# A change to a kernel

A Trainium2 kernel in raw Bass. Each change is traced through the code before it is run; then its result is given, and at the end why.

## The inputs

The reference program's inputs, by name, type and shape:

~~~text
x: float32 [8, 112, 512]
ctx_2048: float32 [8, 375, 512]
L0_xattn_q_w: float32 [512, 512]
L0_xattn_q_b: float32 [512]
L0_xattn_k_w: float32 [512, 512]
L0_xattn_k_b: float32 [512]
L0_xattn_v_w: float32 [512, 512]
L0_xattn_v_b: float32 [512]
L0_xattn_k_img_w: float32 [512, 512]
L0_xattn_k_img_b: float32 [512]
L0_xattn_v_img_w: float32 [512, 512]
L0_xattn_v_img_b: float32 [512]
L0_xattn_o_w: float32 [512, 512]
L0_xattn_o_b: float32 [512]
L0_xattn_norm_q_w: float32 [512]
L0_xattn_norm_k_w: float32 [512]
L0_xattn_norm_k_img_w: float32 [512]
L0_ffn_W1: float32 [8, 512, 1024]
L0_ffn_b1: float32 [8, 1024]
L0_ffn_W2: float32 [8, 1024, 1024]
L0_ffn_b2: float32 [8, 1024]
L0_ffn_W3: float32 [8, 1024, 512]
L0_ffn_b3: float32 [8, 512]
L0_ffn_Wg: float32 [512, 8]
L0_ffn_bg: float32 [8]
~~~

## The kernel

This version passes the check below. Parts that the changes do not touch are left out, as marked.

~~~python
from contextlib import ExitStack
import concourse.bass as bass
from concourse import mybir
F32 = mybir.dt.float32
F32R = mybir.dt.float32r
U32 = mybir.dt.uint32
I32 = mybir.dt.int32
ALU = mybir.AluOpType
ACT = mybir.ActivationFunctionType
AX = mybir.AxisListType
P = 128
B, L, D = 8, 112, 512
NC = D // P
NH, HD = 16, 32
IMG, KEYS = 257, 375
TXT = KEYS - IMG
IMGE = IMG + 1
KT = 3
TAIL = KEYS - 2 * P
TOK = L + KEYS
E, H = 8, 1024
T = B * L
BLOCK = 256
MAX_BLOCKS = (2 * T - E) // BLOCK + E
PIECE = 2048
PIECES = 8
LN_EPS, RMS_EPS = 1e-5, 1e-6
WQ, WKI, WK, WVI, WV, WO = range(6)
V_QB, V_KB, V_KIB, V_VB, V_VIB, V_NQ, V_NK, V_NKI = range(8)
# ... lines 30 to 41 left out
FIRST, LAST, DONE = 0, B - 1, B
def tile_use(name, b):
# ... lines 44 to 47 left out
    elif isinstance(b, int) and b == FIRST:
        g = len(SLOT) - 2 + before_o
    elif isinstance(b, int) and b >= LAST:
        g = 15 * LAST + 12 + {"v2": 0, "o": b - LAST + 1}[name]
# ... lines 52 to 58 stand in the diff
def cross_attention_moe(nc, x, ctxT, ctx_last, wT, vecs, o_b, wg, bg, experts, b12, b3, out):
    with ExitStack() as ctx:
        def sb(name, shape, dt=F32):
            return ctx.enter_context(nc.sbuf_tensor(name, shape, dt))
# ... lines 63 to 66 left out
        slots_d = nc.dram_tensor("slots_d", ((MAX_BLOCKS + 1) * BLOCK, D), F32).ap()
        x1_d = nc.dram_tensor("x1_d", (B, L, D), F32).ap()
        vlast_d = nc.dram_tensor("vlast_d", (B, D), F32).ap()
        w2 = sb("w2", [P, 12 * PIECE], F32R)
        c2 = sb("c2", [P, 3000], F32R)
        scr = sb("scr", [P, 14768])
        xn2 = sb("xn2", [P, B, D])
        xb, xn, xr, x1 = sb("xb", [P, D]), sb("xn", [P, D]), sb("xr", [P, D]), sb("x1", [P, D])
# ... lines 75 to 77 left out
        ident, ones = sb("ident", [P, P]), sb("ones", [P, P])
        upper, iota = sb("upper", [P, P]), sb("iota", [P, P])
        vec = sb("vec", [P, 8, NC])
        vbias, nq = sb("vbias", [P, NC]), sb("nq", [P, NC])
        obr = sb("obr", [P, D])
        wgs, bgr = sb("wgs", [P, NC, E]), sb("bgr", [P, E])
# ... lines 84 to 86 left out
        st2, mv2, ve2, rs2 = sb("st2", [P, 6]), sb("mv2", [P, 2]), sb("ve2", [P, 1]), sb("rs2", [P, 1])
        msb, rr = sb("msb", [P, 4]), sb("rr", [P, 4])
        nmax, sums, rsum = sb("nmax", [P, 4, 2]), sb("sums", [P, 4, 2]), sb("rsum", [P, 4, 2])
        xlT = sb("xlT", [P, NC, B])
        xl2 = sb("xl2", [P, 2, NC, B], F32R)
        vlast = x1[0:B, :]
        off = [0]
# ... lines 94 to 101 stand in the diff
        sqf = sq.rearrange("p c k -> p (c k)")
        ssum = sqf[:, 0:512]
        diag = sqf[:, 2 * TOK:2 * TOK + 512]
# ... lines 105 to 139 stand in the diff
        hL = [w2[:, (9 + 2 * i) * PIECE:(10 + 2 * i) * PIECE].rearrange("p (c n) -> p c n", c=8) for i in range(2)]
# ... lines 141 to 147 stand in the diff
        pvb = psum("pvb", [P, 512])
        hid = [tiles[:, 0, :], tiles[:, 1, :], tiles[:, 2, :], pvb[:, :]]
        xTb = scores
        yb = ptb
        S = {n: sem(n) for n in (
            "vec_in", "small_in", "aggr", "rows_done", "held", "experts_over", "wh_done", "wl_done", "xl_in", "xlh", "xll", "consts", "zeroed", "zero_stored",
            "vbias_done", "nq_done", "vlast_mm", "vlast_sb", "vlast_out",
            "x_in", "c_in", "ch_done", "cl_done", "xr_in", "xr_ob", "ln1_stats", "ln1_mv", "ln1_var", "ln1_rstd", "xn_done",
            "ln2_stats", "ln2_mv", "ln2_var", "ln2_rstd", "xn2_done", "xh_done", "xl_done",
# ... lines 157 to 163 stand in the diff
        tile_free = [sem(f"tile_free{i}") for i in range(3)]
        wraw_in = [sem(f"wraw_in{i}") for i in range(2)]
        raw_in = [sem(f"raw_in{i}") for i in range(4)]
        fin_in = [sem(f"fin_in{i}") for i in range(4)]
        x1_in = [sem(f"x1_in{i}") for i in range(4)]
        out_done = [sem(f"out_done{i}") for i in range(4)]
        def taken(eng, name, b):
            bank, cnt = tile_use(name, b)
            eng.wait_ge(tile_free[bank], cnt + 1)
# ... lines 173 to 181 left out
        fixed = lambda b, v: isinstance(b, int) and b == v
        has_prep = lambda b: not (fixed(b, LAST) or fixed(b, DONE))
        has_tail = lambda b: not (fixed(b, -1) or fixed(b, FIRST))
        has_heads = lambda b: not (fixed(b, -1) or fixed(b, DONE))
# ... lines 186 to 190 left out
        def _(sp):
# ... lines 192 to 202 left out
            def body(b, p):
                if has_prep(b):
                    if not isinstance(b, int) or b < LAST - 1:
                        sp.wait_ge(S["ch_done"], 2 * (b + 2))
                        sp.wait_ge(S["cl_done"], 2 * (b + 2))
                        sp.dma_start(cr, ctxT[bass.ds(b + 2, 1)].rearrange("a p c k -> (a p) c k")).then_inc(S["c_in"], 16)
                        sp.wait_ge(S["xn_done"], b + 2)
                        sp.dma_start(xb[0:L, :], x[bass.ds(b + 2, 1)].rearrange("a p d -> (a p) d")).then_inc(S["x_in"], 16)
                if fixed(b, -1):
                    sp.wait_ge(S["zeroed"], 1)
                    zero = xn2[:, :, :].rearrange("p b d -> p (b d)")
                    rows = slots_d.shape[0] // P
                    flat = slots_d.rearrange("(p r) d -> p (r d)", r=rows)
                    for r in range(0, rows, B):
                        n = min(B, rows - r) * D
                        sp.dma_start(flat[:, r * D:r * D + n], zero[:, 0:n]).then_inc(S["zero_stored"], 16)
                    sp.wait_ge(S["vlast_sb"], 1)
                    sp.dma_start(vlast_d, vlast).then_inc(S["vlast_out"], 16)
# ... lines 221 to 231 stand in the diff
            with sp.Fori(0, (B - 2) // 2 - 1) as i:
                body(2 * i + 1, 1)
                body(2 * i + 2, 0)
            body(LAST - 2, 1)
# ... lines 236 to 250 stand in the diff
                    e = sp.value_load(ebi[0:1, bass.ds(j + 1, 1)], min_val=0, max_val=E - 1)
                    sp.wait_ge(S["xT_ready"], j + 1)
                    sp.dma_start(xs, slots_d[bass.ds((j + 1) * BLOCK, BLOCK), :].rearrange("(t p) d -> p t d", p=P)).then_inc(S["xs_in"], 16)
                    for pc in range(PIECES):
                        sp.wait_ge(S["eh_done"], PIECES * j + pc + 5)
                        sp.wait_ge(S["el_done"], PIECES * j + pc + 5)
                        sp.dma_start(raw[pc % 4], experts[bass.ds(e, 1), pc].rearrange("a p n -> (a p) n")).then_inc(raw_in[pc % 4], 16)
                    sp.wait_ge(S["y_sb"], j + 1)
                    sp.dma_start(slots_d[bass.ds(j * BLOCK, BLOCK), :].rearrange("(t p) d -> p t d", p=P), ys).then_inc(S["y_out"], 16)
                    sp.wait_ge(S["y_out"], 16 * (j + 1))
                    sp.sem_inc(S["held"], 1)
            for slot in range(4):
                sp.wait_ge(raw_in[slot], 16 * 2 * (used + 1))
# ... lines 264 to 283 left out
        def _(pool):
# ... lines 285 to 296 left out
            def rstd(b_count, mv, ve, rs, tag):
                pool.wait_ge(S[tag + "_mv"], b_count)
                pool.tensor_tensor(ve[0:L, :], mv[0:L, 1:2], lneps[0:L, :], ALU.add).then_inc(S[tag + "_var"], 1)
                pool.wait_ge(S[tag + "_var"], b_count)
                pool.tensor_tensor(rs[0:L, :], ve[0:L, :], mhalf[0:L, 0:1], ALU.pow).then_inc(S[tag + "_rstd"], 1)
            def head_queries(b, p, c):
                pool.wait_ge(S["q_done"], b + 1)
                if not (fixed(b, 0) and c < 2):
                    pool.wait_ge(S["s_ready"], NH * b + 4 * (c - 1))
                pool.tensor_tensor(qz[:, c % 2, :, :], qn[:, p, c:c + 1, :].to_broadcast([P, 4, L]),
                                   rows_of[:, :].unsqueeze(2).to_broadcast([P, 4, L]), ALU.mult).then_inc(S["qz_done"], 1)
            def body(b, p):
                if has_heads(b):
                    head_queries(b, p, 1)
# ... lines 311 to 320 stand in the diff
                if has_heads(b):
                    head_queries(b, p, 3)
                if has_prep(b):
                    n = b + 1
                    pool.wait_ge(S["squares"], (NC + 2) * (n + 1))
                    pool.tensor_tensor(sq[:, 0:2, :], sq[:, 0:2, :], sq[:, 2:4, :], ALU.add).then_inc(S["sum_a"], 1)
                    pool.wait_ge(S["sum_a"], n + 1)
                    pool.tensor_tensor(sq[:, 0, :], sq[:, 0, :], sq[:, 1, :], ALU.add).then_inc(S["sum_b"], 1)
                    taken(pool, "ms", b)
                    pool.tensor_tensor(rr[:, :], msb[:, :], mhalf[:, :], ALU.pow).then_inc(S["r_done"], 1)
                    pool.wait_ge(S["r_done"], n + 1)
                    if fixed(b, -1):
                        pool.wait_ge(S["nq_done"], 3)
# ... lines 334 to 341 stand in the diff
                    pool.indirect_dma_start(
                        out=slots_d, out_offset=bass.IndirectOffsetOnAxis(ap=slotu[0:L, c, b:b + 1], axis=0),
                        in_=xn2[0:L, b, :], in_offset=None).then_inc(S["scattered"], 16)
            pool.wait_ge(S["experts_over"], 1)
            for b in range(B):
                if b >= 4:
                    pool.wait_ge(S["fin_b"], b - 3)
                for c in range(2):
                    pool.indirect_dma_start(
                        out=fin[b % 4][1 + c][0:L, :], out_offset=None, in_=slots_d,
                        in_offset=bass.IndirectOffsetOnAxis(ap=slotu[0:L, c, b:b + 1], axis=0)).then_inc(fin_in[b % 4], 16)
        @block.scalar
        def _(act):
            def split_weights(i):
                act.wait_ge(wraw_in[i % 2], 16 * (i // 2 + 1))
                act.activation(wH(ORDER[i]), raw_w[i % 2], ACT.Copy).then_inc(S["wh_done"], 1)
# ... lines 358 to 362 left out
            act.activation(xl2[:, 0, :, :], xlT[:, :, :], ACT.Copy).then_inc(S["xlh"], 1)
            def stage(name, b, p):
# ... lines 365 to 367 left out
                bank, cnt = tile_use(name, b)
                if name == "xT":
                    act.wait_ge(tile_ready[bank], cnt + 1)
                    act.activation(xs2[:, 0, :, :], tiles[:, bank, 0:NC * L].rearrange("p (c q) -> p c q", c=NC),
                                   ACT.Copy).then_inc(S["xh_done"], 1)
                if name in ("v0", "v1", "v2"):
# ... lines 374 to 380 stand in the diff
                if name in ("qt", "kt"):
                    rows = L if name == "qt" else TXT
                    act.wait_ge(tile_ready[bank], cnt + 1)
                    act.activation(xn[0:rows, :], tiles[0:rows, bank, :], ACT.Copy).then_inc(tile_free[bank], 1)
# ... lines 385 to 394 stand in the diff
                act.activation(probs[0:L, s, 0:IMG], scores[0:L, h % 2, 0:IMG], ACT.Exp,
                               bias=nmax[0:L, s, 0:1], accum_out=sums[0:L, s, 0:1])
                act.activation(probs[0:L, s, IMG:KEYS], scores[0:L, h % 2, IMG:KEYS], ACT.Exp,
                               bias=nmax[0:L, s, 1:2], accum_out=sums[0:L, s, 1:2]).then_inc(S["exp_done"], 1)
            def take_transposed(b, h):
                act.wait_ge(S["t_ready"], NH * b + h + 1)
                if not (fixed(b, 0) and h < 8):
                    act.wait_ge(S["pv_ready"], NC * b + h // 4 - 1)
                act.activation(probT[:, h % 8, :, :], ptb[:, h % 2, 0:KT * L].rearrange("p (t q) -> p t q", t=KT),
                               ACT.Copy).then_inc(S["pt_done"], 1)
# ... lines 405 to 410 stand in the diff
                        split_ctx(act, b + 2, 0)
                    if fixed(b, -1) and h in WEIGHTS_AT:
                        split_weights(WEIGHTS_AT[h])
                    if h == 2 and has_tail(b):
# ... lines 415 to 422 left out
                    if h in (6, 10, 14) and has_heads(b):
                        take_attended(b, (h - 6) // 4)
                    for name in STAGE_AT[h]:
                        if has(name, b):
# ... lines 427 to 457 stand in the diff
            with act.Fori(0, MAX_BLOCKS) as j:
                with act.If(j < used):
                    e = act.value_load(ebi[0:1, bass.ds(j, 1)], min_val=0, max_val=E - 1)
                    for pc in range(PIECES):
                        if pc < 6:
# ... lines 463 to 468 left out
                        if pc < 6:
                            act.wait_ge(S["hid_ready"], 16 * j + CHUNKS[pc][-1] + 1)
                        else:
                            act.wait_ge(S["y_piece"], 2 * j + pc - 5)
# ... lines 473 to 476 left out
        def _(dve):
# ... lines 478 to 489 left out
                dve.tensor_tensor(cL[:, :, PARTS[i]], cr[:, :, PARTS[i]], cH[:, :, PARTS[i]].bitcast(F32), ALU.subtract).then_inc(S["cl_done"], 1)
# ... lines 491 to 495 left out
            def ln_apply(count, dst, src, mv, rs, tag, done):
                dve.wait_ge(S[tag + "_rstd"], count)
                dve.tensor_scalar(dst, src[0:L, :], mv[0:L, 0:1], rs[0:L, 0:1], ALU.subtract, ALU.mult).then_inc(S[done], 1)
            def split_weights(i):
                dve.wait_ge(S["wh_done"], i + 1)
                dve.tensor_tensor(wL(ORDER[i]), raw_w[i % 2], wH(ORDER[i]).bitcast(F32), ALU.subtract).then_inc(S["wl_done"], 1)
# ... lines 502 to 504 left out
            dve.wait_ge(S["x_in"], 16)
            ln_stats(1, xb, st1, mv1, "ln1")
            split_weights(1)
            ln_apply(1, xn[0:L, :], xb, mv1, rs1, "ln1", "xn_done")
# ... lines 509 to 515 stand in the diff
            def stage(name, b, p):
                n = b + 1
                bank, cnt = tile_use(name, b)
                tile = tiles[:, bank, :]
                if name in ("v0", "v1", "v2", "qt", "kt"):
                    return
                if name == "o":
                    dve.wait_ge(tile_ready[bank], cnt + 1)
                    dve.wait_ge(S["xr_ob"], b)
                    dve.tensor_tensor(x1[0:L, :], tile[0:L, :], xr[0:L, :], ALU.add).then_inc(tile_free[bank], 1)
                    return
                if name == "rb":
                    dve.wait_ge(tile_ready[bank], cnt + 1)
# ... lines 529 to 534 left out
                if name == "xT":
                    dve.wait_ge(S["xh_done"], n + 1)
                    dve.tensor_tensor(xs2[:, 1, :, :], tile[:, 0:NC * L].rearrange("p (c q) -> p c q", c=NC),
                                      xs2[:, 0, :, :].bitcast(F32), ALU.subtract).then_inc(tile_free[bank], 1)
                    return
                dve.wait_ge(tile_ready[bank], cnt + 1)
                if name == "q":
                    dve.tensor_tensor(qn[:, 1 - p, :, :], tile[:, 0:NC * L].rearrange("p (c q) -> p c q", c=NC),
                                      vec[:, V_QB, :].unsqueeze(2).to_broadcast([P, NC, L]), ALU.add).then_inc(tile_free[bank], 1)
# ... lines 544 to 554 stand in the diff
                dve.tensor_reduce(nmax[0:L, h % 4, 1:2], scores[0:L, h % 2, IMG:KEYS], AX.X, ALU.max, negate=True).then_inc(S["max_done"], 1)
            def normalise(b, h):
                s = h % 4
                dve.wait_ge(S["exp_done"], NH * b + h + 1)
                dve.reciprocal(rsum[0:L, s, :], sums[0:L, s, :]).then_inc(S["rsum_done"], 1)
                dve.wait_ge(S["rsum_done"], NH * b + h + 1)
                dve.tensor_scalar(probs[0:L, s, 0:IMG], probs[0:L, s, 0:IMG], rsum[0:L, s, 0:1], None, ALU.mult)
                dve.tensor_scalar(probs[0:L, s, IMG:KEYS], probs[0:L, s, IMG:KEYS], rsum[0:L, s, 1:2], None,
                                  ALU.mult).then_inc(S["p_ready"], 1)
            def attended_low(b, g):
# ... lines 565 to 570 stand in the diff
                        split_weights(WEIGHTS_AT[h])
                    if fixed(b, -1) and h == 15:
                        dve.wait_ge(S["wl_done"], 6)
                        dve.memset(probs[:, :, KEYS:KT * P], 0.0)
                    if has_heads(b):
# ... lines 576 to 583 left out
                    if h in KEYS_AT and (has_prep if h == 15 else has_heads)(b):
                        c, step = KEYS_AT[h]
                        bank = tile_use("rb", b + step)[0]
                        normalise_keys(tiles[:, bank, :], p if step else 1 - p, c)
                        if c == NC - 1:
                            dve.wait_ge(S["k_done"], NC * (b + 1))
                            dve.sem_inc(tile_free[bank], 1)
# ... lines 591 to 597 left out
                    if h == 3 and has_prep(b) and not fixed(b, -1):
                        ln_apply(b + 2, xn[0:L, :], xb, mv1, rs1, "ln1", "xn_done")
                    if h == 5 and has_tail(b):
                        dve.wait_ge(tile_free[tile_use("o", b)[0]], tile_use("o", b)[1] + 1)
                        ln_stats(b, x1, st2, mv2, "ln2")
# ... lines 603 to 617 stand in the diff
                steps[0] += 1
                ins.then_inc(S["route"], 1)
# ... lines 620 to 629 stand in the diff
            after(dve.tensor_reduce(sm[0:L, :], ex[0:L], AX.X, ALU.add))
            after(dve.reciprocal(rc[0:L, :], sm[0:L, :]))
            after(dve.tensor_tensor(gw[0:L], ex[0:L], bc(rc[0:L, :].unsqueeze(2), full), ALU.mult))
            for b in range(B):
                last = dve.max(top[0:L, b, :], gw[0:L, b, :])
# ... lines 635 to 637 left out
            after(last)
            after(dve.tensor_copy(tif[0:L], topi[0:L, :, :]))
            dve.tensor_copy(topw[0:L, 0, :], top[0:L, :, 0])
            dve.tensor_copy(topw[0:L, 1, :], top[0:L, :, 1])
            number = bc(iota[0:L, 0:E].unsqueeze(1), full)
# ... lines 643 to 684 stand in the diff
            with dve.Fori(0, MAX_BLOCKS) as j:
                with dve.If(j < used):
                    e = dve.value_load(ebi[0:1, bass.ds(j, 1)], min_val=0, max_val=E - 1)
                    for pc in range(PIECES):
                        if pc < 6:
                            for m in CHUNKS[pc]:
# ... lines 691 to 694 left out
                                dve.tensor_tensor(hL[lay][:, c, :], gel[:, m % 4, :], hH[lay][:, c, :].bitcast(F32),
                                                  ALU.subtract).then_inc(S["hl_done"], 1)
# ... lines 697 to 709 left out
        def _(pe):
# ... lines 711 to 714 left out
            def stage(name, lo, hi, b, p):
                n = b + 1
                bank, cnt = tile_use(name, b)
# ... lines 718 to 720 left out
                if name in ("xT", "q", "kx"):
# ... lines 722 to 725 left out
                    rows = TXT if name == "kx" else L
                    for c in range(NC):
                        mm = pe.transpose(tile[:, c * rows:(c + 1) * rows], xn[0:rows, c * P:(c + 1) * P], ident[0:rows, 0:rows])
                elif name in ("qt", "kt"):
# ... lines 730 to 732 left out
                    rows = L if name == "qt" else TXT
                    for c in range(lo, hi):
# ... lines 735 to 740 left out
                        mm = pe.matmul(tile[0:rows, :], vl, wh[:, c, :], start=False, stop=(c == NC - 1))
                elif name[0] == "k":
# ... lines 743 to 746 left out
                    for c in range(lo, hi):
                        mm = three(tile[:, 0:IMGE], wh[:, c, o * P:(o + 1) * P], wl[:, c, o * P:(o + 1) * P],
                                   cH[:, c, 0:IMGE], cL[:, c, 0:IMGE], c == 0, c == NC - 1)
                elif name[0] == "v":
                    t = int(name[1])
                    rows = P if t < 2 else TAIL
                    wh, wl = wv(WVI if t < 2 else WV)
                    for c in range(lo, hi):
# ... lines 755 to 757 left out
                        mm = pe.matmul(tile[0:rows, :], cl, wh[:, c, :], start=False, stop=(c == NC - 1))
                elif name == "ms":
                    pe.wait_ge(S["sum_b"], n + 1)
                    for t in range(4):
                        mm = pe.matmul(tile[:, t:t + 1], ssum[:, t * P:(t + 1) * P], ones[:, 0:1], start=True, stop=True)
                elif name == "rb":
                    pe.wait_ge(S["diag_done"], n + 1)
                    mm = pe.matmul(tile[:, :], ones[:, :], diag, start=True, stop=True)
                elif name == "o":
                    if lo == 0:
                        pe.wait_ge(S["al_done"], NC * b)
                    wh, wl = wv(WO)
                    for c in range(lo, hi):
                        pe.matmul(tile[0:L, :], a2[:, 0, c, :], wh[:, c, :], start=(c == 0), stop=False)
                        pe.matmul(tile[0:L, :], a2[:, 0, c, :], wl[:, c, :], start=False, stop=False)
                        mm = pe.matmul(tile[0:L, :], a2[:, 1, c, :], wh[:, c, :], start=False, stop=(c == NC - 1))
                if hi == GROUPS[name]:
                    mm.then_inc(tile_ready[bank], 1)
            def score(b, p, h):
                if h % 4 == 0:
                    pe.wait_ge(S["qz_done"], NC * b + h // 4 + 1)
# ... lines 779 to 785 stand in the diff
                    pe.wait_ge(S["pt_done"], NH * b + h - 1)
                for t in range(KT):
                    mm = pe.transpose(ptb[:, h % 2, t * L:(t + 1) * L], probs[0:L, h % 4, t * P:(t + 1) * P], ident[0:L, 0:L])
                mm.then_inc(S["t_ready"], 1)
            def attend(b, p, g):
                pe.wait_ge(S["pt_done"], NH * b + 4 * g + 4)
# ... lines 792 to 802 stand in the diff
                if fixed(b, -1):
                    pe.wait_ge(S["nq_done"], 3)
                    pe.wait_ge(S["wl_done"], 1)
                for h in range(NH):
                    if has_heads(b):
# ... lines 808 to 815 left out
                    if h in (6, 10, 14) and has_heads(b):
                        attend(b, p, (h - 6) // 4)
                    for name, lo, hi in FILL[h]:
                        if has(name, b):
# ... lines 820 to 825 stand in the diff
                    wh, wl = wv(WVI)
                    for c in range(NC):
                        pe.matmul(pvb[0:B, :], xl2[:, 0, c, :], wh[:, c, :], start=(c == 0), stop=False)
                        pe.matmul(pvb[0:B, :], xl2[:, 0, c, :], wl[:, c, :], start=False, stop=False)
                        mm = pe.matmul(pvb[0:B, :], xl2[:, 1, c, :], wh[:, c, :], start=False, stop=(c == NC - 1))
# ... lines 831 to 858 stand in the diff
                pe.wait_ge(S["xTl_done"], j)
                for c in range(NC):
                    for t in range(2):
                        mm = pe.transpose(xTb[:, c // 2, (c % 2) * BLOCK + t * P:(c % 2) * BLOCK + (t + 1) * P],
                                          xs[:, t, c * P:(c + 1) * P], ident[:, :])
                mm.then_inc(S["xT_ready"], 1)
            turn(0)
            used = pe.value_load(ebi[0:1, MAX_BLOCKS + 1:MAX_BLOCKS + 2], min_val=1, max_val=MAX_BLOCKS)
            with pe.Fori(0, MAX_BLOCKS) as j:
                with pe.If(j < used):
                    pe.wait_ge(S["xTl_done"], j + 1)
                    for pc in range(PIECES):
                        pe.wait_ge(S["el_done"], PIECES * j + pc + 1)
                        slot = pc % 4
                        if pc < 6:
# ... lines 874 to 877 left out
                            for i in range(per):
                                m = 4 * pc + i if pc < 2 else 8 + 2 * (pc - 2) + i
                                pe.wait_ge(S["gel_done"], 16 * j + m + 1)
                                for c in range(K):
                                    if pc == 2 and i == 0:
                                        pe.wait_ge(S["hl_done"], 16 * j + c + 5)
                                    mm = three(hid[m % 4][:, 0:BLOCK], wh[:, c, i * P:(i + 1) * P], wl[:, c, i * P:(i + 1) * P],
                                               vh[:, c, :], vl[:, c, :], c == 0, c == K - 1)
                                mm.then_inc(S["hid_ready"], 1)
                        else:
# ... lines 888 to 891 left out
                            for i in range(4):
                                f = 4 * (pc - 6) + i
                                pe.wait_ge(S["hl_done"], 16 * j + 8 + f + 5)
                                for t in range(2):
# ... lines 896 to 898 left out
                                    mm = pe.matmul(yb[:, t, :], h_lo, wh[:, i, :], start=False, stop=(f == 7))
# ... lines 900 to 940 left out
~~~

## The check

Each version is built for the chip and then run in the instruction-level simulator with its race detector on. The run must end, and the outputs must be finite and agree with the reference within bounds. A version can fail by a data race, a semaphore race, a deadlock, NaN or inf, wrong values, a read of memory that it has not written, or a refusal by the build. The simulator fills memory that was never written with NaN and refuses most reads of bytes that still belong to an earlier tile.

## Change 1, to the kernel above

~~~diff
--- before.py
+++ after.py
@@ -52,7 +52,7 @@
     else:
         return i % 3, 5 * b + 4 + i // 3
     return g % 3, g // 3
-AFTER = 15 * LAST + 15
+FULL = -(-T // BLOCK)
 PARTS = (slice(0, 2 * P), slice(2 * P, KEYS))
 ROWS = (MAX_BLOCKS + 1) * BLOCK // P
 ZERO_STORES = -(-ROWS // B)
@@ -94,8 +94,11 @@
         def part(n):
             off[0] += n
             return scr[:, off[0] - n:off[0]]
-        kn = part(2 * NC * KEYS).rearrange("p (b c k) -> p b c k", b=2, c=NC)
-        vn = part(2 * KT * D).rearrange("p (b t d) -> p b t d", b=2, t=KT)
+        kn, vn = [None, None], [None, None]
+        for i in (1, 0):
+            even_at = off[0]
+            kn[i] = part(NC * KEYS).rearrange("p (c k) -> p c k", c=NC)
+            vn[i] = part(KT * D).rearrange("p (t d) -> p t d", t=KT)
         cr = part(NC * KEYS).rearrange("p (c k) -> p c k", c=NC)
         sq = part(NC * TOK).rearrange("p (c k) -> p c k", c=NC)
         qz = part(2 * 4 * L).rearrange("p (c j q) -> p c j q", c=2, j=4)
@@ -105,35 +108,39 @@
         probs_at = off[0]
         probs = part(4 * KT * P).rearrange("p (s k) -> p s k", s=4)
         probT = part(8 * KT * L).rearrange("p (s t q) -> p s t q", s=8, t=KT)
+        lg = part(64).rearrange("p (b e) -> p b e", b=B)
         assert off[0] <= 14768
+        xt = xr[:, 0:NC * L].rearrange("p (c q) -> p c q", c=NC)
         raw_w = [scr[:, probs_at + i * PIECE:probs_at + (i + 1) * PIECE] for i in range(2)]
         wH = lambda m: w2[:, 2 * m * PIECE:(2 * m + 1) * PIECE]
         wL = lambda m: w2[:, (2 * m + 1) * PIECE:(2 * m + 2) * PIECE]
         wv = lambda m: (wH(m).rearrange("p (c o) -> p c o", c=NC), wL(m).rearrange("p (c o) -> p c o", c=NC))
         cH = c2[:, 0:1500].rearrange("p (c k) -> p c k", c=NC)
         cL = c2[:, 1500:3000].rearrange("p (c k) -> p c k", c=NC)
-        lg, ex, gw = (scr[:, 64 * i:64 * i + 64].rearrange("p (b e) -> p b e", b=B) for i in range(3))
+        ex, gw = (scr[:, 64 * i:64 * i + 64].rearrange("p (b e) -> p b e", b=B) for i in range(1, 3))
         mx, sm, rc = (scr[:, 192 + 8 * i:200 + 8 * i] for i in range(3))
         top = scr[:, 256:320].rearrange("p (b e) -> p b e", b=B)
         tif, sel1, sel2, msk, slotm, tmp1, tmp2 = (
             scr[:, 320 + 64 * i:384 + 64 * i].rearrange("p (b e) -> p b e", b=B) for i in range(7))
-        pre = scr[:, 768:840].rearrange("p (b e) -> p b e", b=B + 1)
+        notbelow = scr[:, 768:768 + E * E].rearrange("p (a b) -> p a b", a=E)
+        upto = scr[:, 1056:1056 + E * E].rearrange("p (a b) -> p a b", a=E)
+        begun = scr[:, 1120:1120 + E * FULL].rearrange("p (a b) -> p a b", a=E)
+        multiples, count = scr[:, 1200:1200 + FULL], scr[:, 1208:1208 + E]
         nblk, ends, base = scr[:, 840:848], scr[:, 848:856], scr[:, 856:864]
         slotf = scr[:, 864:880].rearrange("p (c b) -> p c b", c=2)
         cmpb = scr[:, 896:896 + 16 * E].rearrange("p (j e) -> p j e", e=E)
         ebf = scr[:, 1024:1040]
-        xt = scr[:, 1056:1056 + 2 * NC * L].rearrange("p (s c q) -> p s c q", s=2, c=NC)
         topi = sb("topi", [P, B, E], U32)
         slotu = sb("slotu", [P, 2, B], U32)
         topw = sb("topw", [P, 2, B])
         rows_of = sb("rows_of", [P, 4])
         ebi = sb("ebi", [1, 16], I32)
-        off[0] = 2048
+        off[0] = even_at
         raw = [part(PIECE) for _ in range(4)]
         xs = part(2 * D).rearrange("p (t d) -> p t d", t=2)
         ys = part(2 * D).rearrange("p (t d) -> p t d", t=2)
         gel = part(4 * BLOCK).rearrange("p (s n) -> p s n", s=4)
-        assert off[0] <= 14768
+        assert even_at + 3 * PIECE <= probs_at - 2 * 4 * L and off[0] <= 14768 - 128
         EH = [w2[:, i * PIECE:(i + 1) * PIECE] for i in range(4)]
         EL = [w2[:, (4 + i) * PIECE:(5 + i) * PIECE] for i in range(4)]
         hH = [w2[:, (8 + 2 * i) * PIECE:(9 + 2 * i) * PIECE].rearrange("p (c n) -> p c n", c=8) for i in range(2)]
@@ -141,7 +148,7 @@
         xTH = c2[:, 0:1024].rearrange("p (c n) -> p c n", c=NC)
         xTL = c2[:, 1024:2048].rearrange("p (c n) -> p c n", c=NC)
         b3s = xn2
-        fin = [[scr[:, 2048 + (3 * s + i) * D:2048 + (3 * s + i + 1) * D] for i in range(3)] for s in range(4)]
+        fin = [[scr[:, even_at + (3 * s + i) * D:even_at + (3 * s + i + 1) * D] for i in range(3)] for s in range(4)]
         tiles = psum("tiles", [P, 3, 512])
         scores = psum("scores", [P, 2, 512])
         ptb = psum("ptb", [P, 2, 512])
@@ -157,7 +164,7 @@
             "squares", "sum_a", "sum_b", "r_done", "diag_done", "q_done", "k_done", "qz_done",
             "vrow_in", "s_ready", "max_done", "exp_done", "rsum_done", "p_ready", "t_ready", "pt_done",
             "pv_ready", "ah_done", "al_done", "x1_stored",
-            "xt_done", "gate_ready", "route", "g_exp", "rank_ready", "slots_done", "scattered", "b3_in",
+            "xg_done", "gate_in", "lg_done", "xt_done", "gate_ready", "route", "g_exp", "rank_ready", "slotu_done", "slots_done", "scattered", "b3_in",
             "eh_done", "el_done", "y_piece", "hid_ready", "gel_done", "hh_done", "hl_done",
             "xs_in", "xT_ready", "xTh_done", "xTl_done", "y_sb", "y_out", "fin_a", "fin_b")}
         tile_ready = [sem(f"tile_ready{i}") for i in range(3)]
@@ -221,11 +228,19 @@
                     sp.wait_ge(S["vlast_out"], 16)
                 if has_heads(b):
                     taken(sp, "v2", b)
-                    sp.dma_start(vn[0:1, p, KT - 1, :], vlast_d[bass.ds(b, 1), :]).then_inc(S["vrow_in"], 16)
+                    sp.dma_start(vn[p][0:1, KT - 1, :], vlast_d[bass.ds(b, 1), :]).then_inc(S["vrow_in"], 16)
                 if has_tail(b):
                     taken(sp, "o", b)
                     sp.dma_start(x1_d[bass.ds(b - 1, 1)].rearrange("a p d -> (a p) d"), x1[0:L, :]).then_inc(S["x1_stored"], 16)
+                if fixed(b, LAST):
+                    sp.wait_ge(S["pv_ready"], NC * LAST)
+                    sp.wait_ge(S["cl_done"], 2 * B)
+                    sp.wait_ge(S["k_done"], NC * B)
+                    for pc in range(3):
+                        sp.dma_start(raw[pc], experts[0, pc]).then_inc(raw_in[pc], 16)
                 if has_heads(b):
+                    if has_tail(b):
+                        sp.wait_ge(S["gate_ready"], b)
                     sp.dma_start(xr[0:L, :], x[bass.ds(b, 1)].rearrange("a p d -> (a p) d")).then_inc(S["xr_in"], 16)
             body(-1, 1)
             body(FIRST, 0)
@@ -236,15 +251,15 @@
             body(LAST - 1, 0)
             body(LAST, 1)
             body(DONE, 0)
-            sp.wait_ge(S["scattered"], 16 * 2 * B)
-            sp.dma_start(b3s[:, :, :].rearrange("p e d -> p (e d)"), b3.rearrange("(a e) d -> a (e d)", a=1).partition_broadcast(P)).then_inc(S["b3_in"], 16)
-            sp.dma_start(xs, slots_d[0:BLOCK, :].rearrange("(t p) d -> p t d", p=P)).then_inc(S["xs_in"], 16)
-            e0 = sp.value_load(ebi[0:1, 0:1], min_val=0, max_val=E - 1)
-            for pc in range(PIECES):
+            sp.wait_ge(S["pv_ready"], NC * B)
+            for pc in range(3, PIECES):
                 if pc >= 4:
                     sp.wait_ge(S["eh_done"], pc - 3)
                     sp.wait_ge(S["el_done"], pc - 3)
-                sp.dma_start(raw[pc % 4], experts[bass.ds(e0, 1), pc].rearrange("a p n -> (a p) n")).then_inc(raw_in[pc % 4], 16)
+                sp.dma_start(raw[pc % 4], experts[0, pc]).then_inc(raw_in[pc % 4], 16)
+            sp.wait_ge(S["scattered"], 16 * 2 * B)
+            sp.dma_start(xs, slots_d[0:BLOCK, :].rearrange("(t p) d -> p t d", p=P)).then_inc(S["xs_in"], 16)
+            sp.dma_start(b3s[:, :, :].rearrange("p e d -> p (e d)"), b3.rearrange("(a e) d -> a (e d)", a=1).partition_broadcast(P)).then_inc(S["b3_in"], 16)
             used = sp.value_load(ebi[0:1, MAX_BLOCKS + 1:MAX_BLOCKS + 2], min_val=1, max_val=MAX_BLOCKS)
             with sp.Fori(0, MAX_BLOCKS) as j:
                 with sp.If(j < used):
@@ -311,10 +326,6 @@
                 if has_prep(b):
                     rstd(b + 2, mv1, ve1, rs1, "ln1")
                 if has_heads(b):
-                    if fixed(b, FIRST):
-                        pool.wait_ge(S["small_in"], 64)
-                    pool.wait_ge(S["xr_in"], 16 * (b + 1))
-                    pool.tensor_tensor(xr[0:L, :], xr[0:L, :], obr[0:L, :], ALU.add).then_inc(S["xr_ob"], 1)
                     head_queries(b, p, 2)
                 if has_tail(b):
                     rstd(b, mv2, ve2, rs2, "ln2")
@@ -334,8 +345,13 @@
                     pool.tensor_tensor(diag.rearrange("p (t n) -> p t n", t=4), ident[:, :].unsqueeze(1).to_broadcast([P, 4, P]),
                                        rr[:, :].unsqueeze(2).to_broadcast([P, 4, P]), ALU.mult).then_inc(S["diag_done"], 1)
                     head_queries(b + 1, 1 - p, 0)
+                if has_heads(b):
+                    if fixed(b, FIRST):
+                        pool.wait_ge(S["small_in"], 64)
+                    pool.wait_ge(S["xr_in"], 16 * (b + 1))
+                    pool.tensor_tensor(xr[0:L, :], xr[0:L, :], obr[0:L, :], ALU.add).then_inc(S["xr_ob"], 1)
             bodies(pool, body)
-            pool.wait_ge(S["slots_done"], 1)
+            pool.wait_ge(S["slotu_done"], 1)
             pool.wait_ge(S["zero_stored"], 16 * ZERO_STORES)
             for c in range(2):
                 for b in range(B):
@@ -374,7 +390,7 @@
                     t = int(name[1])
                     rows = P if t < 2 else TAIL
                     act.wait_ge(tile_ready[bank], cnt + 1)
-                    act.activation(vn[0:rows, p if t == 2 else 1 - p, t, :], tiles[0:rows, bank, :], ACT.Copy).then_inc(tile_free[bank], 1)
+                    act.activation(vn[p if t == 2 else 1 - p][0:rows, t, :], tiles[0:rows, bank, :], ACT.Copy).then_inc(tile_free[bank], 1)
                 if name == "q":
                     taken(act, "q", b)
                     act.activation(sq[:, :, 0:L], qn[:, 1 - p, :, :], ACT.Square).then_inc(S["squares"], 1)
@@ -385,10 +401,10 @@
                 if name in ("k0", "k1", "k2", "k3"):
                     taken(act, name, b)
                     c = int(name[1])
-                    act.activation(sq[:, c, L:L + IMG], kn[:, 1 - p, c, 0:IMG], ACT.Square).then_inc(S["squares"], 1)
+                    act.activation(sq[:, c, L:L + IMG], kn[1 - p][:, c, 0:IMG], ACT.Square).then_inc(S["squares"], 1)
                 if name == "kx":
                     taken(act, "kx", b)
-                    act.activation(sq[:, :, L + IMG:TOK], kn[:, 1 - p, :, IMG:KEYS], ACT.Square).then_inc(S["squares"], 1)
+                    act.activation(sq[:, :, L + IMG:TOK], kn[1 - p][:, :, IMG:KEYS], ACT.Square).then_inc(S["squares"], 1)
             def weigh(b, p, h):
                 s = h % 4
                 act.wait_ge(S["max_done"], NH * b + h + 1)
@@ -405,6 +421,9 @@
             def take_attended(b, g):
                 act.wait_ge(S["pv_ready"], NC * b + g + 1)
                 act.activation(a2[:, 0, g, :], pvb[:, 0:L], ACT.Identity, bias=vbias[:, g:g + 1]).then_inc(S["ah_done"], 1)
+            def convert(use, slot):
+                act.wait_ge(raw_in[slot], 16 * (use + 1))
+                act.activation(EH[slot], raw[slot], ACT.Copy).then_inc(S["eh_done"], 1)
             def body(b, p):
                 for h in range(NH):
                     if h == 0 and has_prep(b) and not fixed(b, -1):
@@ -427,31 +446,24 @@
                             stage(name, b, p)
                     if h == 1 and has_prep(b) and not fixed(b, -1):
                         split_ctx(act, b + 2, 1)
+                    if h == 9 and has_tail(b):
+                        act.wait_ge(S["gate_in"], b)
+                        act.activation(xt, pvb[:, 0:NC * L].rearrange("p (c q) -> p c q", c=NC), ACT.Copy).then_inc(S["xt_done"], 1)
+                    if fixed(b, LAST) and h in (8, 10, 12):
+                        convert(0, (h - 8) // 2)
                     if fixed(b, -1) and h == 15:
                         act.wait_ge(S["vlast_mm"], 1)
                         act.activation(vlast, pvb[0:B, :], ACT.Copy).then_inc(S["vlast_sb"], 1)
                         act.wait_ge(S["vbias_done"], 1)
             bodies(act, body)
-            for b in range(B):
-                g = AFTER + b
-                act.wait_ge(tile_ready[g % 3], g // 3 + 1)
-                if b >= 2:
-                    act.wait_ge(S["gate_ready"], b - 1)
-                act.activation(xt[:, b % 2, :, :], tiles[:, g % 3, 0:NC * L].rearrange("p (c q) -> p c q", c=NC),
-                               ACT.Copy).then_inc(tile_free[g % 3], 1)
             act.wait_ge(S["route"], 3)
             act.activation(ex[0:L], lg[0:L], ACT.Exp).then_inc(S["g_exp"], 1)
-            act.wait_ge(S["slots_done"], 1)
-            e = act.value_load(ebi[0:1, 0:1], min_val=0, max_val=E - 1)
-            def convert(use, slot):
-                act.wait_ge(raw_in[slot], 16 * (use + 1))
-                act.activation(EH[slot], raw[slot], ACT.Copy).then_inc(S["eh_done"], 1)
             def split_input(j):
                 act.wait_ge(S["xT_ready"], j + 1)
                 act.activation(xTH, xTb[:, :, :].rearrange("p b (c n) -> p (b c) n", n=BLOCK), ACT.Copy).then_inc(S["xTh_done"], 1)
             act.sem_inc(S["gel_done"], 4)
-            for pc in range(4):
-                convert(0, pc)
+            convert(0, 3)
+            act.wait_ge(S["slots_done"], 1)
             split_input(0)
             act.wait_ge(S["small_in"], 64)
             used = act.value_load(ebi[0:1, MAX_BLOCKS + 1:MAX_BLOCKS + 2], min_val=1, max_val=MAX_BLOCKS)
@@ -509,7 +521,7 @@
             dve.wait_ge(S["xlh"], 1)
             dve.tensor_tensor(xl2[:, 1, :, :], xlT[:, :, :], xl2[:, 0, :, :].bitcast(F32), ALU.subtract).then_inc(S["xll"], 1)
             def normalise_keys(tile, p, c):
-                k = kn[:, p, c, :]
+                k = kn[p][:, c, :]
                 dve.scalar_tensor_tensor(k[:, 0:IMG], k[:, 0:IMG], vec[:, V_NKI, c:c + 1], tile[:, L:L + IMG], ALU.mult, ALU.mult)
                 dve.scalar_tensor_tensor(k[:, IMG:KEYS], k[:, IMG:KEYS], vec[:, V_NK, c:c + 1], tile[:, L + IMG:TOK],
                                          ALU.mult, ALU.mult).then_inc(S["k_done"], 1)
@@ -544,11 +556,11 @@
                 elif name == "ms":
                     dve.tensor_scalar(msb[:, :], tile[:, 0:4], 1.0 / D, RMS_EPS, ALU.mult, ALU.add).then_inc(tile_free[bank], 1)
                 elif name == "kx":
-                    dve.tensor_tensor(kn[:, 1 - p, :, IMG:KEYS], tile[:, 0:NC * TXT].rearrange("p (c k) -> p c k", c=NC),
+                    dve.tensor_tensor(kn[1 - p][:, :, IMG:KEYS], tile[:, 0:NC * TXT].rearrange("p (c k) -> p c k", c=NC),
                                       vec[:, V_KB, :].unsqueeze(2).to_broadcast([P, NC, TXT]), ALU.add).then_inc(tile_free[bank], 1)
                 else:
                     c = int(name[1])
-                    dve.tensor_scalar(kn[:, 1 - p, c, 0:IMG], tile[:, 0:IMG], vec[:, V_KIB, c:c + 1], None, ALU.add).then_inc(tile_free[bank], 1)
+                    dve.tensor_scalar(kn[1 - p][:, c, 0:IMG], tile[:, 0:IMG], vec[:, V_KIB, c:c + 1], None, ALU.add).then_inc(tile_free[bank], 1)
             def maxima(b, h):
                 dve.wait_ge(S["s_ready"], NH * b + h + 1)
                 dve.tensor_reduce(nmax[0:L, h % 4, 0:1], scores[0:L, h % 2, 0:IMG], AX.X, ALU.max, negate=True)
@@ -565,6 +577,9 @@
                 dve.wait_ge(S["ah_done"], NC * b + g + 1)
                 dve.scalar_tensor_tensor(a2[:, 1, g, :], pvb[:, 0:L], vbias[:, g:g + 1], a2[:, 0, g, :].bitcast(F32),
                                          ALU.add, ALU.subtract).then_inc(S["al_done"], 1)
+            def convert(q, slot):
+                dve.wait_ge(S["eh_done"], q + 1)
+                dve.tensor_tensor(EL[slot], raw[slot], EH[slot].bitcast(F32), ALU.subtract).then_inc(S["el_done"], 1)
             def body(b, p):
                 for h in range(NH):
                     if fixed(b, -1) and h in WEIGHTS_AT:
@@ -603,15 +618,24 @@
                     for name in STAGE_AT[h]:
                         if has(name, b):
                             stage(name, b, p)
-                    if h == 7 and has_tail(b):
+                    if h == 6 and has_tail(b):
                         if fixed(b, LAST) or fixed(b, DONE):
                             dst = xn2[0:L, b - 1, :]
                         else:
                             dst = xn2[0:L, bass.ds(b - 1, 1), :].rearrange("p a d -> p (a d)")
                             dve.wait_ge(S["zero_stored"], 16 * ZERO_STORES)
                         ln_apply(b, dst, x1, mv2, rs2, "ln2", "xn2_done")
-                    if h == NH - 1 and has_tail(b):
+                    if h == 7 and has_tail(b):
                         dve.wait_ge(S["x1_stored"], 16 * b)
+                        dve.tensor_scalar(x1[0:L, :], x1[0:L, :], mv2[0:L, 0:1], rs2[0:L, 0:1], ALU.subtract, ALU.mult).then_inc(S["xg_done"], 1)
+                    if h == 12 and has_tail(b):
+                        dve.wait_ge(S["gate_ready"], b)
+                        dst = lg[0:L, b - 1:b, :] if fixed(b, LAST) or fixed(b, DONE) else lg[0:L, bass.ds(b - 1, 1), :]
+                        dve.tensor_tensor(dst, pvb[0:L, 0:E].unsqueeze(1), bgr[0:L, :].unsqueeze(1), ALU.add).then_inc(S["lg_done"], 1)
+                    if h == 0 and fixed(b, FIRST):
+                        dve.wait_ge(S["small_in"], 64)
+                    if fixed(b, LAST) and h in (8, 10, 12):
+                        convert((h - 8) // 2, (h - 8) // 2)
             bodies(dve, body)
             steps = [0]
             def after(ins):
@@ -620,10 +644,10 @@
                 dve.wait_ge(S["route"], steps[0])
             bc = lambda ap, shape: ap.to_broadcast(shape)
             full = [L, B, E]
-            dve.wait_ge(S["gate_ready"], B)
-            dve.wait_ge(S["small_in"], 64)
-            after(dve.tensor_tensor(lg[0:L], scores[0:L, 0, 0:B * E].rearrange("p (b e) -> p b e", b=B),
-                                    bc(bgr[0:L, :].unsqueeze(1), full), ALU.add))
+            number8 = iota[:, 0:E]
+            dve.tensor_tensor(notbelow, bc(number8.unsqueeze(2), [P, E, E]), bc(number8.unsqueeze(1), [P, E, E]), ALU.is_ge)
+            after(dve.tensor_scalar(multiples, iota[:, 0:FULL], float(BLOCK), None, ALU.mult))
+            dve.wait_ge(S["lg_done"], B)
             after(dve.tensor_reduce(mx[0:L, :], lg[0:L], AX.X, ALU.max))
             after(dve.tensor_tensor(lg[0:L], lg[0:L], bc(mx[0:L, :].unsqueeze(2), full), ALU.subtract))
             dve.wait_ge(S["g_exp"], 1)
@@ -643,42 +667,30 @@
             dve.tensor_tensor(sel1[0:L], bc(tif[0:L, :, 0:1], full), number, ALU.is_equal)
             after(dve.tensor_tensor(sel2[0:L], bc(tif[0:L, :, 1:2], full), number, ALU.is_equal))
             after(dve.tensor_tensor(msk[0:L], sel1[0:L], sel2[0:L], ALU.add))
-            mask_made = steps[0]
             dve.wait_ge(S["rank_ready"], 1)
-            after(dve.memset(pre[:, 0, :], 0.0))
-            totals = ptb[:, 0, 0:B * E].rearrange("p (b e) -> p b e", b=B)
-            for b in range(B):
-                after(dve.tensor_tensor(pre[:, b + 1, :], totals[:, b, :], pre[:, b, :], ALU.add))
-            count = pre[:, B, :]
-            after(dve.tensor_scalar(nblk, count, 0.0, None, ALU.is_gt))
-            for k in range(1, -(-T // BLOCK)):
-                after(dve.scalar_tensor_tensor(nblk, count, float(k * BLOCK), nblk, ALU.is_gt, ALU.add))
-            after(dve.tensor_copy(ends, nblk))
-            for k in range(1, E):
-                after(dve.tensor_tensor(ends[:, k:k + 1], ends[:, k:k + 1], ends[:, k - 1:k], ALU.add))
+            after(dve.tensor_reduce(count, ptb[:, 0, 0:B * E].rearrange("p (b e) -> p e b", b=B), AX.X, ALU.add))
+            after(dve.tensor_tensor(begun, bc(count.unsqueeze(2), [P, E, FULL]), bc(multiples.unsqueeze(1), [P, E, FULL]), ALU.is_gt))
+            after(dve.tensor_reduce(nblk, begun, AX.X, ALU.add))
+            after(dve.tensor_scalar(nblk[:, 0:1], nblk[:, 0:1], 1.0, None, ALU.max))
+            after(dve.tensor_tensor(upto, notbelow, bc(nblk.unsqueeze(1), [P, E, E]), ALU.mult))
+            after(dve.tensor_reduce(ends, upto, AX.X, ALU.add))
             after(dve.tensor_tensor(base, ends, nblk, ALU.subtract))
             after(dve.tensor_scalar(base, base, float(BLOCK), None, ALU.mult))
-            after(dve.tensor_tensor(slotm[0:L], scores[0:L, 1, 0:B * E].rearrange("p (b e) -> p b e", b=B), pre[0:L, 0:B, :], ALU.add))
-            after(dve.tensor_tensor(slotm[0:L], slotm[0:L], bc(base[0:L, :].unsqueeze(1), full), ALU.add))
+            after(dve.tensor_tensor(slotm[0:L], scores[0:L, 1, 0:B * E].rearrange("p (b e) -> p b e", b=B), bc(base[0:L, :].unsqueeze(1), full), ALU.add))
             dve.tensor_tensor(tmp1[0:L], slotm[0:L], sel1[0:L], ALU.mult)
             after(dve.tensor_tensor(tmp2[0:L], slotm[0:L], sel2[0:L], ALU.mult))
             dve.tensor_reduce(slotf[0:L, 0, :], tmp1[0:L], AX.X, ALU.add)
             after(dve.tensor_reduce(slotf[0:L, 1, :], tmp2[0:L], AX.X, ALU.add))
-            dve.tensor_copy(slotu[0:L, :, :], slotf[0:L])
+            dve.tensor_copy(slotu[0:L, :, :], slotf[0:L]).then_inc(S["slotu_done"], 1)
             after(dve.tensor_tensor(cmpb[0:1], bc(ends[0:1, :].unsqueeze(1), [1, 16, E]), bc(iota[0:1, 0:16].unsqueeze(2), [1, 16, E]), ALU.is_le))
             after(dve.tensor_reduce(ebf[0:1, :], cmpb[0:1], AX.X, ALU.add))
             after(dve.tensor_scalar(ebf[0:1, :], ebf[0:1, :], float(E - 1), None, ALU.min))
             after(dve.tensor_copy(ebf[0:1, MAX_BLOCKS + 1:MAX_BLOCKS + 2], ends[0:1, E - 1:E]))
             dve.tensor_copy(ebi[0:1, :], ebf[0:1, :]).then_inc(S["slots_done"], 1)
-            def convert(q, slot):
-                dve.wait_ge(S["eh_done"], q + 1)
-                dve.tensor_tensor(EL[slot], raw[slot], EH[slot].bitcast(F32), ALU.subtract).then_inc(S["el_done"], 1)
             def split_input(j):
                 dve.wait_ge(S["xTh_done"], j + 1)
                 dve.tensor_tensor(xTL, xTb[:, :, :].rearrange("p b (c n) -> p (b c) n", n=BLOCK), xTH.bitcast(F32), ALU.subtract).then_inc(S["xTl_done"], 1)
             dve.memset(gel[:, :, :], 0.0).then_inc(S["hl_done"], 4)
-            for pc in range(4):
-                convert(pc, pc)
             split_input(0)
             dve.wait_ge(S["b3_in"], 16)
             used = dve.value_load(ebi[0:1, MAX_BLOCKS + 1:MAX_BLOCKS + 2], min_val=1, max_val=MAX_BLOCKS)
@@ -779,7 +791,7 @@
                     pe.wait_ge(S["k_done"], NC * b + h // 4 + 1)
                 if not (fixed(b, 0) and h < 2):
                     pe.wait_ge(S["exp_done"], NH * b + h - 1)
-                pe.matmul(scores[0:L, h % 2, 0:KEYS], qz[:, (h // 4) % 2, h % 4, :], kn[:, p, h // 4, :], start=True, stop=True).then_inc(S["s_ready"], 1)
+                pe.matmul(scores[0:L, h % 2, 0:KEYS], qz[:, (h // 4) % 2, h % 4, :], kn[p][:, h // 4, :], start=True, stop=True).then_inc(S["s_ready"], 1)
             def transpose(b, h):
                 pe.wait_ge(S["p_ready"], NH * b + h + 1)
                 if not (fixed(b, 0) and h < 2):
@@ -792,11 +804,13 @@
                 if g == 0:
                     pe.wait_ge(S["vrow_in"], 16 * (b + 1))
                 pe.wait_ge(S["al_done"], NC * b + g)
+                if g in (1, 2) and has_tail(b):
+                    pe.wait_ge(S[("xt_done", "lg_done")[g - 1]], b)
                 for t in range(KT):
                     rows = P if t < 2 else TAIL
                     for i in range(4):
                         h = 4 * g + i
-                        mm = pe.matmul(pvb[HD * i:HD * i + HD, 0:L], vn[0:rows, p, t, HD * h:HD * h + HD],
+                        mm = pe.matmul(pvb[HD * i:HD * i + HD, 0:L], vn[p][0:rows, t, HD * h:HD * h + HD],
                                        probT[0:rows, h % 8, t, :], start=(t == 0), stop=(t == KT - 1))
                 mm.then_inc(S["pv_ready"], 1)
             def body(b, p):
@@ -820,6 +834,20 @@
                             if fixed(b, -1) and lo == 0 and name in ("qt", "kt", "v0"):
                                 pe.wait_ge(S["wl_done"], 2 + ("qt", "kt", "v0").index(name))
                             stage(name, lo, hi, b, p)
+                    if h == 8 and has_tail(b):
+                        pe.wait_ge(S["xg_done"], b)
+                        pe.wait_ge(S["al_done"], NC * b + has_heads(b))
+                        for c in range(NC):
+                            mm = pe.transpose(pvb[:, c * L:(c + 1) * L], x1[0:L, c * P:(c + 1) * P], ident[0:L, 0:L])
+                        mm.then_inc(S["gate_in"], 1)
+                    if h == 11 and has_tail(b):
+                        pe.wait_ge(S["xt_done"], b)
+                        pe.wait_ge(S["al_done"], NC * b + 2 * has_heads(b))
+                        for c in range(NC):
+                            mm = pe.matmul(pvb[0:L, 0:E], xt[:, c, :], wgs[:, c, :], start=(c == 0), stop=(c == NC - 1))
+                        mm.then_inc(S["gate_ready"], 1)
+                    if h == 0 and fixed(b, FIRST):
+                        pe.wait_ge(S["small_in"], 64)
                 if fixed(b, -1):
                     pe.wait_ge(S["xll"], 1)
                     pe.wait_ge(S["wl_done"], 6)
@@ -831,28 +859,13 @@
                     mm.then_inc(S["vlast_mm"], 1)
                     pe.wait_ge(S["vlast_sb"], 1)
             bodies(pe, body)
-            pe.wait_ge(S["small_in"], 64)
-            def gate_in(b):
-                g = AFTER + b
-                pe.wait_ge(S["xn2_done"], b + 1)
-                pe.wait_ge(tile_free[g % 3], g // 3)
-                for c in range(NC):
-                    mm = pe.transpose(tiles[:, g % 3, c * L:(c + 1) * L], xn2[0:L, b, c * P:(c + 1) * P], ident[0:L, 0:L])
-                mm.then_inc(tile_ready[g % 3], 1)
-            def gate(b):
-                g = AFTER + b
-                pe.wait_ge(tile_free[g % 3], g // 3 + 1)
-                for c in range(NC):
-                    mm = pe.matmul(scores[0:L, 0, b * E:(b + 1) * E], xt[:, b % 2, c, :], wgs[:, c, :], start=(c == 0), stop=(c == NC - 1))
-                mm.then_inc(S["gate_ready"], 1)
-            gate_in(0)
-            for b in range(B):
-                if b + 1 < B:
-                    gate_in(b + 1)
-                gate(b)
             pe.wait_ge(S["route"], 11)
-            pe.matmul(scores[0:L, 1, 0:B * E], upper[0:L, 0:L], msk[0:L].rearrange("p b e -> p (b e)"), start=True, stop=True)
-            pe.matmul(ptb[:, 0, 0:B * E], ones[0:L, :], msk[0:L].rearrange("p b e -> p (b e)"), start=True, stop=True).then_inc(S["rank_ready"], 1)
+            mask = msk[0:L].rearrange("p b e -> p (b e)")
+            pe.matmul(scores[0:L, 1, 0:B * E], upper[0:L, 0:L], mask, start=True, stop=False)
+            for b in range(B - 1):
+                pe.matmul(scores[0:L, 1, (b + 1) * E:B * E].rearrange("p (b e) -> p b e", e=E), ones[0:L, 0:L],
+                          msk[0:L, b:b + 1, :].to_broadcast([L, B - 1 - b, E]), start=False, stop=(b == B - 2))
+            pe.matmul(ptb[:, 0, 0:B * E], ones[0:L, :], mask, start=True, stop=True).then_inc(S["rank_ready"], 1)
             pe.wait_ge(S["slots_done"], 1)
             def turn(j):
                 pe.wait_ge(S["xs_in"], 16 * (j + 1))
~~~

### Trace

1. The diff, in order.
   - `AFTER` goes and `FULL` = ceil(896/256) = 4 arrives.
   - `kn`/`vn` become per-parity regions of `scr`, with parity 1 first. `lg` gets its own 64 columns and `xt` moves onto `xr`. Routing scratch is re-laid, and `raw`, `xs`, `ys`, `gel` and `fin` start at `even_at`.
   - Semaphores `xg_done`, `gate_in`, `lg_done` and `slotu_done` are added.
   - SP prefetches pieces 0..2 of expert 0 in body LAST and pieces 3..7 after the bodies. `xs` and `b3s` loads follow that loop. The `xr` load waits for `gate_ready`.
   - Pool adds `obr` at the end of a body and scatters after `slotu_done`.
   - ACT copies `xt` at h=9, converts pieces 0..2 in body LAST, and runs `convert(0, 3)` later.
   - DVE scales `x1` in place at h=7, writes `lg` at h=12, and converts at h=8, 10, 12 of LAST. Routing arithmetic is shortened, and its loop of four converts is removed.
   - PE does the gate inside the bodies in `pvb`. The rank matmuls accumulate prefixes.

2. Space in `scr`, in columns.
   - kn[1] 0..1500, vn[1] ..3036 (`even_at`), kn[0] ..4536, vn[0] ..6072, `cr` ..7572, `sq` (4*487=1948) ..9520, `qz` ..10416 (`probs_at`), `probs` ..11952, `probT` ..14640, `lg` ..14704. The limit is 14768, so it fits.
   - The second layout has raw[0] 3036, raw[1] 5084, raw[2] 7132..9180, raw[3] ..11228, `xs` ..12252, `ys` ..13276, `gel` ..14300, which is at most 14640. The first assert reads 9180 <= 9520. Both hold, and `lg` is clear of `gel`.

3. Do the early loads in body LAST (7, p=1) overwrite live data? They cover kn[0], vn[0], `cr` and `sq` up to 9180. Body 7 reads kn[1] and vn[1]. `pv_ready` >= 28 closes the attends of body 6, and with them its scores. `cl_done` >= 16 closes `cr`. `k_done` >= 32 closes the `ms`/`rb` uses of `sq`. Those three waits close it. raw[3] reaches into `qz` and `probs`, and `pv_ready` >= 32 guards it.

4. Weights: EH[0..2] take w2 pieces 0..2 and EL[0..2] take pieces 4..6, which held WQ, WKI, WK and WVI. Body 7 has no prep; `v2` and `o` use WV and WO in pieces 8..11. The live weights are elsewhere.

5. Is `pvb` shared safely?
   - In body b, group 0 is written at h=6. The h=8 transposes wait for `al_done` 4b+1, which follows both readers.
   - `attend` g=1 waits for `xt_done` b. The gate at h=11 waits for `al_done` 4b+2. `attend` g=2 waits for `lg_done` b.
   - Each new owner begins with start=True after the old group closed, so no partial sum loses its bits. For b=DONE, `has_heads` is 0 and the wait is 32, all groups. It closes in every body from 1 to 8.

6. `x1` and `xr`: DVE reads `x1` at h=6, waits `x1_stored` 16*b, then rewrites `x1` in place. PE transposes after `xg_done`. The next `o` write comes after DVE waited `gate_ready` b. ACT writes `xt` over `xr` after `gate_in` b, which follows the `o` read of `xr`. SP reloads `xr` only after `gate_ready` b, and Pool adds after `xr_in` 16*(b+1). The `o` of body b+1 waits `xr_ob` b+1, which Pool supplies at the end of body b. The `small_in` wait at h=0 of FIRST covers `bgr` and `wgs`. The DVE position of `attended_low` is left out, so its slack against PE h=11 cannot be counted.

7. Routing scratch: `notbelow` 768..832, `nblk` onward 840..880, `cmpb` 896..1024, `ebf` ..1040, `upto` 1056..1120, `begun` 1120..1152, `multiples` 1200..1204, `count` 1208..1216. All are disjoint. `route` counts 1 multiples, 2 max, 3 subtract, and ACT's `wait_ge(S["route"], 3)` agrees. Forcing nblk[0] >= 1 makes block 0 belong to expert 0, matching `experts[0, pc]`.

8. Rank: columns (b+1)*8..64 each add the mask of block b through `ones`, for b = 0..6, giving the exclusive prefix. The first matmul wrote all 64 columns with start=True, so the later ones accumulate.

9. Count of first-round conversions. ACT gives `eh_done` 1, 2, 3 in body LAST and 4 from `convert(0, 3)` after `g_exp`. DVE's in-body line is `if fixed(b, LAST) and h in (8, 10, 12): convert((h - 8) // 2, (h - 8) // 2)`, so q = 0, 1, 2 and `el_done` = 3. Who makes EL[3]? The old `for pc in range(4): convert(pc, pc)` is deleted. After `bodies(dve, body)`, what precedes the block loop is routing, `dve.memset(gel...)`, `split_input(0)`, the `b3_in` wait and `value_load`. Neither shown hunk holds `convert(3, 3)`. The lines left out in that stretch are unchanged, and `convert` was formerly defined after them, so they cannot call it.

10. Could a later increment supply the fourth? The first chance is inside DVE's Fori. SP after the bodies: pc=3 loads raw[3]; pc=4 needs eh and el 1; pc=5 needs 2; pc=6 needs 3. pc=7 executes `sp.wait_ge(S["el_done"], pc - 3)`, that is 4, with the value at 3. SP stops before the `scattered` wait, the `xs` load and the `b3s` load.

11. Following the others: PE after `slots_done` runs `turn(0)`, whose `pe.wait_ge(S["xs_in"], 16 * (j + 1))` needs 16, which SP has not issued. ACT's `split_input(0)` waits `xT_ready` 1 from PE. DVE's `split_input(0)` waits `xTh_done` 1 from ACT, and after that `b3_in` 16 from SP. DVE therefore never reaches the loop. The cycle is SP on DVE, DVE on ACT, ACT on PE, PE on SP. It depends on neither data nor timing.

12. Weighing: layout, `pvb` sharing, `xr` reuse and the prefetch guards close on the printed waits. The missing fourth low-part conversion is certain on every schedule. It blocks before any expert matmul could read the unwritten EL[3], so the forecast is a hang and not a wrong value or a bad read. The remaining doubt is the unseen lines of step 6, which would also give a hang if they failed.

Verdict before the run: it deadlocks (chance of passing: 3 in 100).

### Result

The version deadlocked.

~~~text
DeadlockException: Deadlock detected!
simulate(): machine quiescent with 7 timeline(s) still parked — deadlock:
  Core 0: SP waits for DVE, DVE waits for ACT, ACT waits for PE, PE waits for SP.
  The program has branches, so an instruction said to be still to come may never run.
  Core 0: SP is stuck at I-222 (DMACopy, kernel.py:259): el_done (Sem170) is 3 and must be >= 4. DVE I-2801 (TensorTensor, kernel.py:582) would add 1, but comes 29 instructions after I-2731, where DVE is stuck; 7 more instructions would add to it.
  Core 0: DVE is stuck at I-2731 (TensorTensor, kernel.py:692): xTh_done (Sem178) is 0 and must be >= 1. ACT I-1415 (Activation, kernel.py:463) would add 1, but ACT is stuck at it; 1 more instruction would add to it.
  Core 0: ACT is stuck at I-1415 (Activation, kernel.py:463): xT_ready (Sem177) is 0 and must be >= 1. PE I-4564 (Matmult, kernel.py:875) would add 1, but comes 8 instructions after I-4556, where PE is stuck; 1 more instruction would add to it.
  Core 0: PE is stuck at I-4556 (EventSemaphore, just before kernel.py:875): xs_in (Sem176) is 0 and must be >= 16. SP I-224 (DMACopy, kernel.py:261) would add 16, but comes 1 instruction after I-222, where SP is stuck; 1 more instruction would add to it.
  Core 0: PL is stuck at I-657 (RegisterMove, just before kernel.py:366): experts_over (Sem105) is 0 and must be >= 1. SP I-387 (EventSemaphore, just before kernel.py:289) would add 1, but comes 68 instructions after I-222, where SP is stuck.
~~~

## Trying a fix

Step 9 found the fault. SP's `el_done` is 3 and must be 4 because DVE lacks `convert(3, 3)`; its next convert, I-2801, lies beyond its own stop on `xTh_done`. That convert must come before DVE's `split_input(0)`, once raw[3] is free.

~~~diff
--- before.py
+++ after.py
@@ -692,4 +692,5 @@
                 dve.tensor_tensor(xTL, xTb[:, :, :].rearrange("p b (c n) -> p (b c) n", n=BLOCK), xTH.bitcast(F32), ALU.subtract).then_inc(S["xTl_done"], 1)
             dve.memset(gel[:, :, :], 0.0).then_inc(S["hl_done"], 4)
+            convert(3, 3)
             split_input(0)
             dve.wait_ge(S["b3_in"], 16)
~~~

ACT raises `eh_done` to 4 before it waits for `slots_done`, so the added convert can run and raise `el_done` to 4. SP can then load piece 7, `xs` and `b3s`, which frees PE, ACT and DVE in turn. EL[3] is w2 piece 7, free of live weights in body LAST. The later counts then regain their old offsets. The risk is a race or wrong value in the expert loop or routing that the hang hid. Chance of passing: 88 in 100.

The patched version passed the check.

The run confirms that the missing conversion was the one fault the check met; the patched version was not run on a chip. The patch cures it, giving up nothing of the change. "once raw[3] is free" names too weak a condition: `convert(3, 3)` reads raw[3] and waits for `eh_done` 4, so raw[3] is filled and already copied to EH[3]. Right after `dve.wait_ge(S["g_exp"], 1)` the call would also stand before `split_input(0)`.

## Why change 1 failed

The deciding rule comes from the code: a wait for a count needs increments up to that count that do not themselves depend on the wait having passed. Before the change, DVE's loop of four conversions stood ahead of its `split_input(0)`, and SP issued the first `xs` load ahead of the pieces. A chip would hang too, since the Trainium skill's page "Debugging Trainium Hangs" names unsatisfiable semaphore waits as a cause of hangs; not run there.

The trace in hindsight. The forecast before the first run was right: steps 9, 10 and 11 decided it, and they hold.

Step 12 is false in "the unwritten EL[3]": EL[3] is w2 piece 7, which is `wL(3)`, the low half of WVI written by `split_weights`. Stale finite weights lay there.

Steps 6 and 9 leaned on left-out lines, and step 12 guessed that a fault in those of step 6 "would also give a hang". The patched version keeps all those lines and passed, so the simulator met no fault in them, nor in the `pvb`, `xr` and prefetch reuse of steps 3 to 6.

To carry over. When a change splits a loop of producer calls into an early part and a remainder, count each engine's increments separately against the largest wait that must pass before the next producer. Here ACT's remainder was kept and DVE's was lost.
